# A change to a kernel

A Trainium2 kernel in raw Bass. Each change is traced through the code before it is run; then its result is given, and at the end why.

## The inputs

From the reference program:

~~~python
kernel_name = 'mk_decoder_postln_d1_seqx_r8_4e7def'
~~~

The reference program's inputs, by name, type and shape:

~~~text
x: float32 [128, 64, 128]
ctx_1024: float32 [128, 64, 128]
L0_attn_Wq: float32 [128, 128]
L0_attn_bq: float32 [128]
L0_attn_Wk: float32 [128, 128]
L0_attn_bk: float32 [128]
L0_attn_Wv: float32 [128, 128]
L0_attn_bv: float32 [128]
L0_attn_Wg: float32 [128, 128]
L0_attn_bg: float32 [128]
L0_attn_Wo: float32 [128, 128]
L0_attn_bo: float32 [128]
L0_attn_gamma: float32 [128]
L0_attn_beta: float32 [128]
L0_xattn_wq_w: float32 [128, 128]
L0_xattn_wq_b: float32 [128]
L0_xattn_wk_w: float32 [128, 128]
L0_xattn_wk_b: float32 [128]
L0_xattn_wv_w: float32 [128, 128]
L0_xattn_wv_b: float32 [128]
L0_xattn_wo_w: float32 [128, 128]
L0_xattn_wo_b: float32 [128]
L0_ffn_w_qkv: float32 [128, 384]
L0_ffn_w_o: float32 [128, 128]
L0_ffn_g1: float32 [128]
L0_ffn_b1: float32 [128]
L0_ffn_wg: float32 [128, 8]
L0_ffn_w1: float32 [8, 128, 512]
L0_ffn_bb1: float32 [8, 512]
L0_ffn_w2: float32 [8, 512, 128]
L0_ffn_bb2: float32 [8, 128]
L0_ffn_g2: float32 [128]
L0_ffn_b2: float32 [128]
~~~

## The kernel

This version passes the check below. Parts that the changes do not touch are left out, as marked.

~~~python
from contextlib import ExitStack
import numpy as np
import concourse.bass as bass
from concourse import mybir
F32 = mybir.dt.float32
F16 = mybir.dt.float16
BF16 = mybir.dt.bfloat16
U32 = mybir.dt.uint32
ALU = mybir.AluOpType
ACT = mybir.ActivationFunctionType
AX_X = mybir.AxisListType.X
P = 128
S = 64
H = 16
DH = 8
GT = 4
GW = GT * P
EPS = 1e-5
SCALE = DH ** -0.5
E_N = 8
F_N = 512
FC = F_N // P
KINDS = ("ret", "cross", "self")
RW = P + 2
REGION = 66
SPARE = E_N - 1
TRASH = 2 * (E_N + SPARE) * P
COLS = ["a_bq", "a_bk", "a_bg", "a_gamma", "a_beta", "x_bq", "x_bk", "x_bv", "ones_row", "k_zero",
        *(f"slot{i}" for i in range(8))]
ROWS = ["a_bv", "a_bo", "x_bo", "g1", "b1", "g2", "b2"]
HEAD_ROWS = np.array([(8 * (p // 64) + p % 8) * DH + p // 8 % 8 for p in range(P)])
def shape_constants():
    ident = np.eye(P, dtype=np.float32)
    s = np.arange(P) % S
    diff = np.arange(S)[None, :] - s[:, None]
    decay = np.where(diff >= 0, np.power(np.float32(0.99), diff.astype(np.float32)), 0).astype(np.float32)
    decay = (decay * np.float32(SCALE)).astype(np.float32)
    mask_t = np.where(diff >= 0, 0, -1e30).astype(np.float32)
    mask_s = np.where(diff <= 0, 0, -1e30).astype(np.float32)
    ones_row = np.zeros(P, np.float32)
    ones_row[[6, 7, 70, 71]] = 1
    return ident, np.concatenate([decay, mask_t, mask_s], 1), ones_row
def routing_constants(tiles):
    f = np.float32
    p = np.arange(P)[:, None]
    ids = TRASH + 2 * (np.arange(tiles)[None] * P + p)
    pads = np.zeros((E_N + SPARE, P, RW), f)
    pads[:, :, P] = 2 * np.arange((E_N + SPARE) * P).reshape(-1, P)
    pads = pads.reshape(-1, RW)
    return {"const_ids": ids.astype(f), "const_tri": np.triu(np.ones((P, P), f), 1),
            "const_rev": (E_N - np.arange(E_N, dtype=f))[None], "const_steps": np.arange(tiles, dtype=f)[None] * P,
            "const_blocks": np.arange(2 * tiles + E_N, dtype=f)[None],
            "const_region": np.tile(np.arange(E_N, dtype=f) * REGION * P, 2 * GT)[None], "const_pads": pads,
            "const_rows": np.arange(1, 2 * tiles + E_N, dtype=f)[None] * P}
class Count:
    def __init__(self, sems, inc):
        self.sems, self.inc = sems, inc
    def of(self, i):
        return self.sems[i % len(self.sems)]
    def __call__(self, i):
        return self.sems[i % len(self.sems)], max(i // len(self.sems) + 1, 0) * self.inc
def build(nc, x, ctxt, wmats, cols, rows, const_ident, const_masks, const_ids, const_tri, const_rev, const_steps, const_blocks, const_region, const_pads, const_rows, wg, w1, bb1t, w2, bb2, out):
    T_N = x.shape[0] * x.shape[1]
    NT = T_N // P
    NG = NT // GT
# ... lines 66 to 68 left out
    def sb(name, shape, dt=F32):
        return in_ctx[-1].enter_context(nc.sbuf_tensor(name, shape, dt))
    def sems(name, n):
        return [ctx.enter_context(nc.semaphore(f"{name}{r}")) for r in range(n)]
    def count(name, inc=1, turns=1):
        return Count(sems(name, turns), inc)
# ... lines 75 to 77 left out
    ident = sb("ident", [P, P])
# ... lines 79 to 81 left out
    MT = 4
    NS = NT // MT
    U = 2 * NT
    NBLK = U + E_N - 1
    WW = 2 * F_N + FC + P
    W1, W2, B1, B2 = 0, F_N, 2 * F_N, 2 * F_N + FC
    buf = nc.dram_tensor("block_rows", ((E_N * REGION + 1 + SPARE) * P, RW), F32).ap()
    ydst = nc.dram_tensor("expert_rows", (TRASH + 2 * T_N, P), F32).ap()
# ... lines 90 to 114 left out
    W = sb("W", [P, wmats.shape[0], P])
# ... lines 116 to 130 left out
    V32 = sb("V32", [P, GW])
    Vh = [sb(f"Vh{p}", [P, GT, 8, 2 * DH + 1], F16) for p in range(3)]
# ... lines 133 to 139 left out
    O = [sb(f"O{p}", [P, GT, P]) for p in range(2)]
    OT = [sb(f"OT{p}", [P, GW]) for p in range(2)]
# ... lines 142 to 144 left out
    bank = ctx.enter_context(nc.psum_tensor("bank", [P, 8, 512], F32))
    S_BANK, T_BANK, PV_BANK = 0, 2, 4
    bankA, bankB = bank[:, 6, :], bank[:, 7, :]
    x2 = nc.dram_tensor("x2_scratch", (T_N, P), F32).ap()
    s_w, s_fill, s_set, s_bar, s_choice = (ctx.enter_context(nc.semaphore(n)) for n in (
# ... lines 150 to 157 left out
    f_xT, f_cT, f_G, f_Q, f_K, f_V, f_mT, f_OT, f_out = (count(f"f_{n}") for n in
                                                         ("xT", "cT", "G", "Q", "K", "V", "mT", "OT", "out"))
    f_xTs, f_cTs, f_gate, f_qh, f_kh, f_Vh, f_mTs, f_OTs, f_On, f_y, f_Kz = (count(f"f_{n}") for n in (
        "xTs", "cTs", "gate", "qh", "kh", "Vh", "mTs", "OTs", "On", "y", "Kz"))
    f_ql, f_kl, f_V32, f_Vl, f_r = (count(f"f_{n}") for n in ("ql", "kl", "V32", "Vl", "r"))
    f_st, f_mv = ([count(f"f_{n}{j}") for j in range(2)] for n in ("st", "mv"))
    f_xb, f_OTg = (count(f"f_{n}") for n in ("xb", "OTg"))
# ... lines 165 to 167 left out
    f_S, f_max, f_T, f_P, f_Pl, f_PV = (count(f"f_{n}") for n in ("S", "max", "T", "P", "Pl", "PV"))
    f_rd, f_O = count("f_rd"), count("f_O")
    def barrier():
        for e in (pe, dve, act, sp):
            e.drain().then_inc(s_bar, 1)
        for e in (pe, dve, act, pool, sp):
            e.wait_ge(s_bar, 4)
    l_ident, l_first, l_col, l_row, l_masks, l_others = (ctx.enter_context(nc.semaphore(n)) for n in (
        "l_ident", "l_first", "l_col", "l_row", "l_masks", "l_others"))
    xg = xf.rearrange("(q t p) d -> q p t d", t=GT, p=P)
    FIRST = 3
    def sp_rows(q):
        sp.dma_start(xs[:, q * GT:(q + 1) * GT, 0:P], xg[q]).then_inc(l_x.of(q), 16)
    by_row = wmats.rearrange("w p n -> p w n")
    sp.dma_start(ident[:, :], const_ident).then_inc(l_ident, 16)
    sp_rows(0)
    sp.dma_start(W[:, 0:5, :], by_row[:, 0:5, :]).then_inc(l_first, 16)
    sp.dma_start(col[:, :], cols).then_inc(l_col, 16)
    sp.dma_start(masks_f[:, :], const_masks).then_inc(l_masks, 16)
# ... lines 187 to 192 left out
    for b in [*Qz, *Kst, *mx, *Vh]:
        letters = " ".join("abc"[:len(b.shape) - 1])
        flat = b.ap() if len(b.shape) == 2 else b[tuple([slice(None)] * len(b.shape))].rearrange(f"p {letters} -> p ({letters})")
        engine = (pool, dve)[settings % 2]
        engine.memset(flat, 1.0 if b in Vh else 0.0).then_inc(s_set, 1)
        settings += 1
    pool.memset(minus_half[:, :], -0.5).then_inc(s_set, 1)
# ... lines 200 to 208 left out
    for p in range(2):
        flat = Kst[p][:, :, :].rearrange("p j t -> p (j t)")
        dve.tensor_scalar(flat, flat, ones_k, None, ALU.add).then_inc(s_set, 1)
    dve.tensor_copy(ident16[:, :], ident[:, :]).then_inc(s_set, 1)
    dve.tensor_copy(identb[:, :], ident[:, :]).then_inc(s_set, 1)
    dve.tensor_copy(masks_b[:, :, :].rearrange("p m s -> p (m s)"), masks_f[:, S:]).then_inc(s_set, 1)
    settings += 5
# ... lines 216 to 221 left out
    CHOICE = 12
# ... lines 223 to 232 left out
    def sp_mixture(j):
        if j < len(mixture):
            sp.dma_start(*mixture[j]).then_inc(s_w, 16)
        else:
            sp.dma_start(buf[(E_N * REGION + 1) * P:, :], const_pads[E_N * P:, :]).then_inc(s_fill, 16)
            sp.dma_start(buf[0:E_N * REGION * P, :].rearrange("(e r) w -> e r w", e=E_N)[:, 0:P, :],
                         const_pads[0:E_N * P, :].rearrange("(e p) w -> e p w", p=P)).then_inc(s_fill, 16)
    LS, LT = 5, 10
    GROUPS = 3 * NG
    TILES = GROUPS * GT
    END = TILES + 30
    def kind(g):
        return KINDS[g // NG]
    def column(name):
        return col[:, COLS.index(name):COLS.index(name) + 1]
    def brow(name):
        return row[:, ROWS.index(name), :].unsqueeze(1).broadcast_to([P, GT, P])
    def weights_of(g):
        w0 = {"ret": 0, "cross": 5, "self": 9}[kind(g)]
        return {n: W[:, w0 + j, :] for j, n in enumerate("QKVOG") if n != "G" or kind(g) == "ret"}
    def tiles_of(g):
        return xs[:, g % NG * GT:(g % NG + 1) * GT, 0:P]
    def group_rows(ap, g):
        return ap.rearrange("(q t p) d -> q p t d", t=GT, p=P)[g % NG]
    def upper(n):
        return P32[n % 2][:, :].bitcast(BF16)[:, 1::2]
    def softmaxed(g):
        return g - NG
    def routed(g):
        return g - 2 * NG
    def last(g):
        return 2 * NG <= g < GROUPS
    def begun(g):
        return 0 <= g < GROUPS
    def sp_load_context(g):
        sp.wait_ge(*f_cT(g - NG - 2))
        sp.dma_start(cg[g % 2][:, :, :], group_rows(ctxf, g)).then_inc(l_c.of(g - NG), 16)
    def sp_stack(g):
        sp.wait_ge(*f_T(GT * (g - 2) + GT - 1))
        sp.wait_ge(*f_ql(g))
        for i in range(2):
            for term, q in enumerate((qh, qh, ql)):
                sp.dma_start(Qz[g % 2][2 * term + i:P:8, i, :, :], q[g % 2][i:P:2, :]).then_inc(l_Q.of(g), 16)
        sp.wait_ge(*f_kl(g))
        for i in range(2):
            for term, k in enumerate((kh, kl, kh)):
                sp.dma_start(Kst[g % 2][2 * term + i:P:8, :, :], k[g % 2][i:P:2, :]).then_inc(l_K.of(g), 16)
    def sp_maxima(g):
        m = softmaxed(g)
        sp.wait_ge(*f_T(GT * (g - 2) + GT - 1))
        sp.wait_ge(*f_mTs(m))
        for i in range(2):
            sp.dma_start(Qz[g % 2][6 + i:P:64, i, :, :], mT[m % 2][8 * i:8 * i + 8, :]).then_inc(l_M.of(m), 16)
    def sp_store(g):
        if kind(g) == "cross":
            sp.wait_ge(*f_y(g))
            sp.dma_start(group_rows(x2, g), tiles_of(g)).then_inc(l_x2.of(g - NG), 16)
    def sp_slot(s):
        g, k = s // GT, s % GT
        if k == 0:
            if begun(g + 1) and kind(g + 1) == "cross":
                sp_load_context(g + 1)
        if k == 1 and begun(g - 2) and kind(g - 2) != "ret":
            sp_maxima(g - 2)
        if k == 1 and begun(g - 6):
            sp_store(g - 6)
        if k == 2 and begun(g - 1):
            if g == 1:
                sp.wait_ge(s_set, settings)
            sp_stack(g - 1)
        if k == 3 and FIRST <= g + FIRST < NG:
            sp_rows(g + FIRST)
        if NG <= s <= NG + len(mixture):
            sp_mixture(s - NG)
    def pe_scores(n):
        g, t, m = n // GT, n % GT, n - NG * GT
        if t == 0:
            pe.wait_ge(*f_qh(g))
            pe.wait_ge(*f_Kz(softmaxed(g)))
        pe.wait_ge(*f_max(m - 1))
        causal = kind(g) == "self"
        if causal:
            for r in range(2):
                pe.matmul(bank[:, S_BANK + r, :], identb[:, :], mask_s.unsqueeze(1).broadcast_to([P, 8, S]), start=True, stop=False)
        for b in range(2):
            at = t * P + b * S
            for r in range(2):
                i = pe.matmul(bank[64 * b:64 * b + 64, S_BANK + r, :], qh[g % 2][64 * r:64 * r + 64, at:at + S],
                              Kz[g % 2][64 * r:64 * r + 64, :, at:at + S], start=not causal, stop=True)
        i.then_inc(f_S.of(m), 1)
    def pe_weights(n):
        g, t = n // GT, n % GT
        if n == 0:
            pe.wait_ge(s_set, settings)
        if t == 0:
            pe.wait_ge(*l_Q(g))
            pe.wait_ge(*l_K(g))
            if kind(g) != "ret":
                pe.wait_ge(*l_M(softmaxed(g)))
        pe.wait_ge(*f_P(n - 1))
        causal = kind(g) == "self"
        if causal:
            for r in range(2):
                pe.matmul(bank[:, T_BANK + r, :], identb[:, :], mask_t.unsqueeze(1).broadcast_to([P, 8, S]), start=True, stop=False)
        for j in range(4):
            for b in range(2):
                at = t * P + b * S
                for r in range(2):
                    i = pe.matmul(bank[64 * b:64 * b + 64, T_BANK + r, j * P:(j + 1) * P],
                                  Kst[g % 2][64 * r:64 * r + 64, j, at:at + S],
                                  Qz[g % 2][64 * r:64 * r + 64, :, j, at:at + S], start=not causal,
                                  stop=not causal or j == 3)
        i.then_inc(f_T.of(n), 1)
    def pe_sums(n):
        g, t = n // GT, n % GT
        nv = 2 * DH if kind(g) == "ret" else 2 * DH + 1
        if t == 0:
            pe.wait_ge(*f_Vl(g))
        if t % 2 == 0:
            pe.wait_ge(*f_O(n // 2 - 1))
        pe.wait_ge(*f_Pl(n))
        up, lo = upper(n), Plo[n % 2]
        for c in range(8):
            cs = slice(c * P, (c + 1) * P)
            for b in range(2):
                rows_b = slice(64 * b, 64 * b + 64)
                at = (t % 2) * 256 + c * 32
                o = bank[:, PV_BANK + b, at:at + nv]
                pe.matmul(o, up[rows_b, cs], Vh[g % 3][rows_b, t, c, 0:nv], start=True, stop=False)
                pe.matmul(o, lo[rows_b, cs], Vh[g % 3][rows_b, t, c, 0:nv], start=False, stop=False)
                i = pe.matmul(o[:, 0:2 * DH], up[rows_b, cs], Vl[g % 3][rows_b, t, c, :], start=False, stop=True)
        i.then_inc(f_PV.of(n), 1)
    def pe_turn(o, v):
        for t in range(GT):
            i = pe.transpose(o[:, t * P:(t + 1) * P], v[:, t, :], ident[:, :])
        return i
    def pe_first(g, k):
        w = weights_of(g)
        source = cT if kind(g) == "cross" else xT
        if k == 0:
            pe.wait_ge(*f_ql(g - 1))
            if kind(g) == "ret":
                pe.wait_ge(*l_x(g))
            else:
                pe.wait_ge(*f_y(g - NG))
            pe_turn(bankA, tiles_of(g)).then_inc(f_xT.of(g), 1)
        if k == 1:
            pe.wait_ge(*f_xTs(g))
            if g in (0, NG):
                pe.wait_ge(*((l_others, 32) if g else (l_first, 16)))
            if kind(g) == "ret":
                pe.matmul(bankA, w["G"], xT[g % 2][:, :], start=True, stop=True).then_inc(f_G.of(g), 1)
            if kind(g) == "cross":
                pe.wait_ge(*l_c(g - NG))
                pe_turn(bankA, cg[g % 2]).then_inc(f_cT.of(g - NG), 1)
        if k == 2:
            if kind(g) == "ret":
                pe.wait_ge(*f_gate(g))
            if kind(g) == "cross":
                pe.wait_ge(*f_cTs(g - NG))
            if kind(g) == "self" and last(g - 6):
                pe.wait_ge(*f_lgs(routed(g - 6)))
            pe.matmul(bankA, w["K"], source[g % 2][:, :], start=True, stop=True).then_inc(f_K.of(g), 1)
        if k == 3:
            pe.wait_ge(*f_kl(g))
            pe.matmul(bankA, w["Q"], xT[g % 2][:, :], start=True, stop=True).then_inc(f_Q.of(g), 1)
    def pe_turn_rows(i):
        g = i + 2 * NG + 6
        if begun(g):
            pe.wait_ge(*f_xTs(g))
        else:
            pe.wait_ge(*f_ql(GROUPS - 1))
        pe.wait_ge(*f_lgs(i - 1))
        pe.wait_ge(*f_h(i))
        pe_turn(bankA, tiles_of(i)).then_inc(f_hT.of(i), 1)
    def pe_router(i):
        if i < NG:
            pe.wait_ge(*f_hTs(i))
        else:
            pe.wait_ge(*f_lgs(i - 1))
        if i >= 1:
            own = chosen[(i - 1) % 2]
            pe.wait_ge(s_choice, 3 + CHOICE * i)
            o = bankA[:, GT * E_N:3 * GT * E_N]
            pe.matmul(o, onesb[0:1, :], regionb[:, :], start=True, stop=False)
            pe.matmul(o, trib[:, :], own[:, 0:2 * GT, :].rearrange("p u e -> p (u e)"), start=False, stop=False)
            for d in range(1, 2 * GT):
                pe.matmul(o[:, d * E_N:], onesb[:, :], own[:, 0:2 * GT - d, :].rearrange("p u e -> p (u e)"),
                          start=False, stop=False)
            j = pe.matmul(o, onesb[:, :], own[:, 2 * GT:, :].broadcast_to([P, 2 * GT, E_N]), start=False, stop=True)
        if i < NG:
            for t in range(GT):
                j = pe.matmul(bankA[:, t * E_N:(t + 1) * E_N], cT[i % 2][:, t * P:(t + 1) * P], wg_sb[:, :], start=True, stop=True)
        j.then_inc(f_lg.of(i), 1)
    def pe_second(g, k):
        if k == 0 and begun(g - 2) and kind(g - 2) != "ret":
            m = softmaxed(g - 2)
            pe.wait_ge(*f_max(GT * m + GT - 1))
            if begun(g - 1):
                pe.wait_ge(*f_Vl(g - 1))
            pe.wait_ge(*f_mTs(m - 1))
            for t in range(GT):
                i = pe.matmul(bankB[0:32, t * P:(t + 1) * P], mx[m % 2][:, t, :], ident16[:, :], start=True, stop=True)
            i.then_inc(f_mT.of(m), 1)
        if k == 1 and begun(g - 4):
            if begun(g - 1):
                pe.wait_ge(*f_Vl(g - 1))
            else:
                pe.wait_ge(*f_r(g - 5))
            if begun(g - 2) and kind(g - 2) != "ret":
                pe.wait_ge(*f_mTs(softmaxed(g - 2)))
            if kind(g - 4) == "ret":
                pe.wait_ge(*f_On(g - 4))
            else:
                pe.wait_ge(*f_O(2 * (g - 4) + 1))
            pe_turn(bankB, O[g % 2]).then_inc(f_OT.of(g - 4), 1)
        if k == 2 and begun(g - 4):
            pe.wait_ge(*f_OTs(g - 4))
            if kind(g - 4) == "ret":
                pe.wait_ge(*f_OTg(g - 4))
            for t in range(GT):
                i = pe.matmul(bankB[:, t * P:(t + 1) * P], OT[g % 2][:, t * P:(t + 1) * P], weights_of(g - 4)["O"],
                              start=True, stop=True)
            i.then_inc(f_out.of(g - 4), 1)
        if k == 3 and begun(g):
            if begun(g - 1):
                pe.wait_ge(*f_Vl(g - 1))
            if begun(g - 2) and kind(g - 2) != "ret":
                pe.wait_ge(*f_mTs(softmaxed(g - 2)))
            if begun(g - 4):
                pe.wait_ge(*f_r(g - 4))
            source = cT if kind(g) == "cross" else xT
            for t in range(GT):
                i = pe.matmul(bankB[:, t * P:(t + 1) * P], source[g % 2][:, t * P:(t + 1) * P], weights_of(g)["V"],
                              start=True, stop=True)
            i.then_inc(f_V.of(g), 1)
    def pe_slot(s):
        g, k = s // GT, s % GT
        if NG * GT <= s - LS < TILES:
            pe_scores(s - LS)
        if begun(g):
            pe_first(g, k)
        if k == 1 and last(g - 6) and s - LT - 1 < TILES:
            pe_turn_rows(routed(g - 6))
        if 0 <= s - LT < TILES:
            pe_weights(s - LT)
        if 0 <= s - LT - 1 < TILES:
            pe_sums(s - LT - 1)
        if k == 1 and (last(g - 6) or last(g - 7)) and s - LT - 1 < TILES:
            pe_router(routed(g - 6))
        pe_second(g, k)
        if s - LT - 1 >= TILES:
            if k == 1 and last(g - 6):
                pe_turn_rows(routed(g - 6))
            if k == 1 and (last(g - 6) or last(g - 7)):
                pe_router(routed(g - 6))
    def act_first(g, k):
        kd = kind(g)
        if k == 0:
            act.wait_ge(*f_V(g - 2))
            act.wait_ge(*f_Q(g - 2))
            act.wait_ge(*f_xT(g))
            act.copy(xT[g % 2][:, :], bankA).then_inc(f_xTs.of(g), 1)
        if k == 1 and kd == "ret":
# ... lines 497 to 514 left out
    def act_key_blocks(g, slots):
        m = softmaxed(g)
        if m >= 2:
            act.wait_ge(*f_S(GT * (m - 2) + GT - 1))
        act.wait_ge(*f_kh(g))
        for slot in slots:
            i = act.activation(Kz[g % 2][:, slot, :], kh[g % 2][:, :], ACT.Identity, scale=column(f"slot{slot}"))
        return i
    def act_values(g):
        if g == 0:
            act.wait_ge(s_set, settings)
        act.wait_ge(*f_PV(GT * (g - 3) + GT - 1))
        if kind(g) == "ret":
            act.wait_ge(*f_V32(g))
            v = V32[:, :]
        else:
            act.wait_ge(*f_V(g))
            v = bankB
        act.copy(Vh[g % 3][:, :, :, 0:2 * DH].rearrange("p t c e -> p (t c) e"),
                 v.rearrange("p (c e) -> p c e", e=2 * DH)).then_inc(f_Vh.of(g), 1)
    def act_maxima(g):
        m = softmaxed(g)
        act.wait_ge(*l_M(m - 2))
        act.wait_ge(*f_mT(m))
        act.copy(mT[m % 2][:, :], bankB[0:32, :]).then_inc(f_mTs.of(m), 1)
    def act_turned(g):
        act.wait_ge(*f_out(g - 2))
        act.wait_ge(*f_OT(g))
        if kind(g) == "ret":
            act.activation(OT[g % 2][:, :], bankB, ACT.Identity, bias=column("a_beta"), scale=column("a_gamma")).then_inc(f_OTs.of(g), 1)
        else:
            act.activation(OT[g % 2][:, :], bankB, ACT.Identity,
                           bias=column("x_bv" if kind(g) == "cross" else "k_zero")).then_inc(f_OTs.of(g), 1)
    def act_turned_rows(i):
        act.wait_ge(*f_lg(i - 2))
        act.wait_ge(*f_hT(i))
        act.copy(cT[i % 2][:, :], bankA).then_inc(f_hTs.of(i), 1)
    def act_weights(n):
        act.wait_ge(*f_T(n))
        act.wait_ge(*f_PV(n - 2))
        act.activation(P32[n % 2][:, :], bank[:, T_BANK:T_BANK + 2, :].rearrange("p r n -> p (r n)"), ACT.Exp,
                       scale=SCALE).then_inc(f_P.of(n), 1)
    def act_normalise(j, g, v):
        act.wait_ge(*f_nm[j](g))
        for t in range(GT):
            i = act.activation(v[:, t, :], v[:, t, :], ACT.Identity, bias=nmr[j][g % 2][:, t, :], scale=rstd[j][g % 2][:, t, :])
        return i
    def act_slot(s):
        g, k = s // GT, s % GT
        if k == 0 and begun(g - 1):
            act_values(g - 1)
        if k == 1 and begun(g - 2) and kind(g - 2) != "ret":
            act_maxima(g - 2)
        if k == 2 and begun(g - 4):
            act_turned(g - 4)
        if k == 1 and last(g - 6):
            act_turned_rows(routed(g - 6))
        if begun(g):
            act_first(g, k)
        if NG * GT <= s - LT < TILES:
            act_weights(s - LT)
        if k == 2 and begun(g) and kind(g) != "ret":
            act_key_blocks(g, range(0, 4))
        if k == 3 and begun(g) and kind(g) != "ret":
            act_key_blocks(g, range(4, 8)).then_inc(f_Kz.of(softmaxed(g)), 1)
        if k == 0 and begun(g - 4) and kind(g - 4) == "ret":
            act_normalise(0, g - 4, O[g % 2]).then_inc(f_On.of(g - 4), 1)
        if k == 0 and begun(g - 6) and not last(g - 6):
            act_normalise(1, g - 6, tiles_of(g - 6)).then_inc(f_y.of(g - 6), 1)
        if k == 0 and last(g - 5):
            act_normalise(1, g - 5, tiles_of(g - 5)).then_inc(f_y.of(g - 5), 1)
    def pool_low(n):
        pool.wait_ge(*f_P(n))
        pool.wait_ge(*f_PV(n - 2))
        pool.tensor_tensor(Plo[n % 2][:, :], P32[n % 2][:, :], upper(n), ALU.subtract).then_inc(f_Pl.of(n), 1)
    def pool_rescale(j, g):
        p = g % 2
        pool.wait_ge(*(f_On, f_y)[j](g - 2))
        pool.wait_ge(*f_mv[j](g))
        pool.tensor_scalar(ve[j][p][:, :, 0], mv[j][p][:, :, 1], EPS, None, ALU.add).then_inc(f_ve[j].of(g), 1)
        pool.tensor_scalar(mv[j][p][:, :, 0], mv[j][p][:, :, 0], -1.0, None, ALU.mult)
        pool.wait_ge(*f_ve[j](g))
        pool.tensor_tensor(rstd[j][p][:, :, 0], ve[j][p][:, :, 0], minus_half[:, :], ALU.pow).then_inc(f_rs[j].of(g), 1)
        pool.wait_ge(*f_rs[j](g))
        pool.tensor_tensor(nmr[j][p][:, :, 0], mv[j][p][:, :, 0], rstd[j][p][:, :, 0], ALU.mult).then_inc(f_nm[j].of(g), 1)
    def pool_dispatch(i, t):
        pool.wait_ge(s_fill, 2 * 16)
        pool.wait_ge(*f_slots(i))
        for c in range(2):
            u = 2 * t + c
            pool.indirect_dma_start(buf[:, :], bass.IndirectOffsetOnAxis(slots[i % 2][:, u:u + 1], 0), xs[:, i * GT + t, :],
                                    None).then_inc(l_rows.of(i), 16)
    def pool_slot(s):
        g, k = s // GT, s % GT
        if k == 1 and begun(g) and kind(g) != "self":
            pool.wait_ge(*f_xT(g))
            pool.tensor_tensor(tiles_of(g), tiles_of(g), brow("a_bo" if kind(g) == "ret" else "x_bo"), ALU.add).then_inc(f_xb.of(g), 1)
        if k == 2 and begun(g - 4) and kind(g - 4) == "ret":
            pool.wait_ge(*f_OTs(g - 4))
            pool.tensor_tensor(OT[g % 2][:, :], OT[g % 2][:, :], gate[(g - 4) % 5][:, :], ALU.mult).then_inc(f_OTg.of(g - 4), 1)
        if k == 0 and last(g - 5):
            pool_rescale(1, g - 5)
        if 0 <= s - LT < TILES:
            pool_low(s - LT)
        if k == 3 and begun(g - 3) and kind(g - 3) == "ret":
            pool_rescale(0, g - 3)
        if k == 1 and begun(g - 5) and not last(g - 5):
            pool_rescale(1, g - 5)
        i = routed((s - 2) // GT - 7)
        if 0 <= i < NG:
            pool_dispatch(i, (s - 2) % GT)
    def dve_maxima(n):
        m = n - NG * GT
        dve.wait_ge(*f_mT(m // GT - 2))
        dve.wait_ge(*f_S(m))
        columns = mx[m // GT % 2][:, n % GT, 0:H].rearrange("p (i r j) -> p r j i", i=2, r=2)
        dve.tensor_reduce(columns, bank[:, S_BANK:S_BANK + 2, :].rearrange("p r (j i k) -> p r j i k", i=2, k=S),
                          AX_X, ALU.max, negate=True).then_inc(f_max.of(m), 1)
    def dve_low(g, ready, slots_free, low, high, bias, done):
        dve.wait_ge(*slots_free)
        dve.wait_ge(*ready(g))
        dve.scalar_tensor_tensor(out=low[g % 2][:, :], in0=bankA, scalar=column(bias), in1=high[g % 2][:, :],
                                 op0=ALU.add, op1=ALU.subtract).then_inc(done.of(g), 1)
    def dve_values(g):
        vh = Vh[g % 3][:, :, :, 0:2 * DH].rearrange("p t c e -> p (t c) e")
        v = bankB
        if kind(g) == "ret":
            dve.wait_ge(*f_V(g))
            dve.tensor_tensor(V32[:, :].rearrange("p (t d) -> p t d", d=P), bankB.rearrange("p (t d) -> p t d", d=P), brow("a_bv"),
                              ALU.add).then_inc(f_V32.of(g), 1)
            v = V32[:, :]
        dve.wait_ge(*f_Vh(g))
        dve.tensor_tensor(Vl[g % 3][:, :, :, :].rearrange("p t c e -> p (t c) e"), v.rearrange("p (c e) -> p c e", e=2 * DH),
                          vh, ALU.subtract).then_inc(f_Vl.of(g), 1)
    def dve_decayed(n):
        dve.wait_ge(*f_T(n))
        dve.wait_ge(*f_PV(n - 2))
        dve.tensor_tensor(P32[n % 2][:, :].rearrange("p (h k) -> p h k", k=S),
                          bank[:, T_BANK:T_BANK + 2, :].rearrange("p r (h k) -> p (r h) k", k=S),
                          decay.unsqueeze(1).broadcast_to([P, H, S]), ALU.mult).then_inc(f_P.of(n), 1)
    def dve_results(n):
        g, pair = n // GT, n // 2
        pv = bank[:, PV_BANK:PV_BANK + 2, :].rearrange("p b (t c e) -> p b t c e", t=2, e=32)
        rd = rden[pair % 2]
        dve.wait_ge(*f_OT(g - 2))
        dve.wait_ge(*f_PV(n))
        if kind(g) != "ret":
            m = pair - 2 * NG
            dve.reciprocal(rd[:, :, :, :], pv[:, :, :, :, 2 * DH]).then_inc(f_rd.of(m), 1)
            dve.wait_ge(*f_rd(m))
        t0 = pair % 2 * 2
        ov = O[g % 2][:, t0:t0 + 2, :].rearrange("p t (c i e) -> p t c i e", i=2, e=DH)
        for b in range(2):
            for i2 in range(2):
                half = slice(64 * i2, 64 * i2 + 64)
                o = ov[64 * b:64 * b + 64, :, :, i2, :]
                a = pv[half, b, :, :, i2 * DH:(i2 + 1) * DH]
                if kind(g) == "ret":
                    i = dve.tensor_copy(o, a)
                else:
                    i = dve.tensor_tensor(o, a, rd[half, b, :, :].unsqueeze(3).broadcast_to([64, 2, 8, DH]), ALU.mult)
        i.then_inc(f_O.of(pair), 1)
    def dve_scalars(j, g, v):
        p = g % 2
        dve.wait_ge(*f_nm[j](g - 2))
        for t in range(GT):
            i = dve.bn_stats(st[j][p][:, t, :], v[:, t, :])
        i.then_inc(f_st[j].of(g), 1)
        dve.wait_ge(*f_st[j](g))
        for t in range(GT):
            i = dve.bn_aggr(mv[j][p][:, t, :], st[j][p][:, t, :])
        i.then_inc(f_mv[j].of(g), 1)
    def dve_residual(g):
        dve.wait_ge(*f_out(g))
        if kind(g) == "self":
            dve.wait_ge(*l_x2(g - 2 * NG))
        else:
            dve.wait_ge(*f_xb(g))
        dve.tensor_tensor(tiles_of(g), bankB.rearrange("p (t d) -> p t d", d=P), tiles_of(g), ALU.add).then_inc(f_r.of(g), 1)
    def dve_affine(g):
        i = routed(g)
        dve.wait_ge(*f_y(g))
        dve.tensor_tensor(tiles_of(g), tiles_of(g), brow("g1"), ALU.mult).then_inc(f_hg.of(i), 1)
        dve.wait_ge(*f_hg(i))
        dve.tensor_tensor(tiles_of(g), tiles_of(g), brow("b1"), ALU.add).then_inc(f_h.of(i), 1)
    rev_b = rev[:, :].unsqueeze(1).broadcast_to([P, GT, E_N])
    def dve_routing_constants():
        dve.wait_ge(s_w, 16 * len(mixture))
        dve.tensor_copy(trib[:, :], tri[:, :]).then_inc(s_choice, 1)
        dve.tensor_copy(regionb[:, :], region[:, :]).then_inc(s_choice, 1)
        dve.tensor_copy(xs[:, :, P], ids[:, :]).then_inc(s_choice, 1)
    def dve_router(i):
# ... lines 707 to 714 left out
        if i >= 1:
            dve.wait_ge(*l_rows(i - 3))
            dve.wait_ge(*f_spread(i - 1))
            dve.tensor_reduce(place[:, :], places[:, :, :], AX_X, ALU.add).then_inc(f_place.of(i - 1), 1)
            dve.wait_ge(*f_place(i - 1))
            dve.tensor_scalar(slots[(i - 1) % 2][:, :], place[:, :], float(P), None, ALU.add).then_inc(f_slots.of(i - 1), 1)
    def dve_choose(i, c):
        n = 3 + i * (CHOICE) + 6 * c
# ... lines 723 to 729 left out
                          ALU.is_equal).then_inc(s_choice, 1)
        dve.wait_ge(s_choice, n + 2)
        dve.tensor_tensor(pr[:, :, :], eq[:, :, :], rev_b, ALU.mult).then_inc(s_choice, 1)
        dve.wait_ge(s_choice, n + 3)
        dve.tensor_reduce(best, pr[:, :, :], AX_X, ALU.max).then_inc(s_choice, 1)
        dve.wait_ge(s_choice, n + 4)
        dve.tensor_tensor(mine, rev_b, best.unsqueeze(2).broadcast_to([P, GT, E_N]), ALU.is_equal).then_inc(s_choice, 1)
        dve.wait_ge(s_choice, n + 5)
        if c == 0:
            dve.scalar_tensor_tensor(out=lg2[:, :, :], in0=mine, scalar=-1e30, in1=lg[:, :, :],
                                     op0=ALU.mult, op1=ALU.add).then_inc(s_choice, 1)
            dve.wait_ge(s_choice, n + 6)
        else:
            with nc.allow_low_precision(reason="counts of at most 2 * NT, which bfloat16 holds exactly"):
                dve.tensor_reduce(chosen[(i + 1) % 2][:, 2 * GT, :], chosen[i % 2][:, :, :].rearrange("p u e -> p e u"), AX_X,
                                  ALU.add).then_inc(s_choice, 1)
    def dve_slot(s):
        g, k = s // GT, s % GT
        if k == 0 and begun(g - 1):
            dve_values(g - 1)
        if k == 3 and begun(g - 4):
            dve_residual(g - 4)
        if NG * GT <= s - LS < TILES:
            dve_maxima(s - LS)
        if k == 3 and begun(g):
            dve_low(g, f_qh, l_Q(g - 2), ql, qh, {"ret": "a_bq", "cross": "x_bq", "self": "k_zero"}[kind(g)], f_ql)
        if k == 2 and begun(g):
            dve_low(g, f_kh, l_K(g - 2), kl, kh, {"ret": "a_bk", "cross": "x_bk", "self": "k_zero"}[kind(g)], f_kl)
        if 0 <= s - LT < NG * GT:
            dve_decayed(s - LT)
        if 0 <= s - LT - 1 < TILES and (s - LT - 1) % 2:
            dve_results(s - LT - 1)
        if k == 2 and begun(g - 3) and kind(g - 3) == "ret":
            dve.wait_ge(*f_O(2 * (g - 3) + 1))
            dve_scalars(0, g - 3, O[(g - 3) % 2])
        if k == 1 and begun(g - 5) and not last(g - 5):
            dve.wait_ge(*f_r(g - 5))
            dve_scalars(1, g - 5, tiles_of(g - 5))
        if k == 3 and last(g - 4):
            dve.wait_ge(*f_r(g - 4))
            dve_scalars(1, g - 4, tiles_of(g - 4))
        if s == 2 * NG * GT:
            dve_routing_constants()
        if k == 1 and last(g - 5) and s - LT - 1 < TILES:
            dve_affine(g - 5)
        if k == 1 and (last(g - 6) or last(g - 7)):
            dve_router(routed(g - 6))
        if k == 1 and last(g - 5) and s - LT - 1 >= TILES:
            dve_affine(g - 5)
        if k == 2 and last(g - 6):
            dve_choose(routed(g - 6), 0)
        if k == 0 and last(g - 7):
            dve_choose(routed(g - 7), 1)
    s_table = ctx.enter_context(nc.semaphore("s_table"))
    s_table_pe = ctx.enter_context(nc.semaphore("s_table_pe"))
    def pe_tables():
        pe.wait_ge(s_choice, 3 + CHOICE * NG)
        pe.matmul(bank[0:E_N, 0, 0:1], chosen[NG % 2][:, 2 * GT, :], onesb[:, 0:1], start=True, stop=True).then_inc(s_table_pe, 1)
        pe.wait_ge(s_table, 3)
        pe.matmul(bank[0:E_N, 1, 0:1], tri[0:E_N, 0:E_N], n_blocks[:, :], start=True, stop=True).then_inc(s_table_pe, 1)
        pe.wait_ge(s_table, 7)
        pe.matmul(bank[:, 2, 0:NBLK], ones8[:, :], past[:, 0:NBLK], start=True, stop=True)
        pe.matmul(bank[0:1, 3, 0:NBLK], ones8[0:1, 0:1], rows_at[:, :], start=True, stop=False)
        pe.matmul(bank[0:1, 3, 0:NBLK], step[:, :], past[:, 0:NBLK], start=False, stop=False)
        pe.matmul(bank[0:1, 3, 0:NBLK], less[:, :], past[:, 1:], start=False, stop=True).then_inc(s_table_pe, 1)
    def dve_tables():
        dve.wait_ge(s_table_pe, 1)
        dve.tensor_copy(cnt[:, :], bank[0:E_N, 0, 0:1]).then_inc(s_table, 1)
        dve.wait_ge(s_table, 1)
        dve.tensor_scalar(fuller[:, :], steps128[0:E_N, :], cnt[:, :], None, ALU.is_lt).then_inc(s_table, 1)
        dve.wait_ge(s_table, 2)
        dve.tensor_reduce(n_blocks[:, :], fuller[:, :], AX_X, ALU.add).then_inc(s_table, 1)
        dve.wait_ge(s_table, 3)
        dve.scalar_tensor_tensor(out=less[:, :], in0=n_blocks[:, :], scalar=-float(P), in1=cnt[:, :], op0=ALU.mult,
                                 op1=ALU.add).then_inc(s_table, 1)
        dve.tensor_scalar(step[:, :], cnt[:, :], -1.0, float(REGION * P), ALU.mult, ALU.add).then_inc(s_table, 1)
        dve.wait_ge(s_table_pe, 2)
        dve.tensor_tensor(end_block[:, :], bank[0:E_N, 1, 0:1], n_blocks[:, :], ALU.add).then_inc(s_table, 1)
        dve.wait_ge(s_table, 6)
        dve.tensor_scalar(past[:, :], blocks_row[0:E_N, :], end_block[:, :], None, ALU.is_ge).then_inc(s_table, 1)
        dve.wait_ge(s_table_pe, 3)
        dve.tensor_copy(row_of[:, :], bank[0:1, 3, 0:NBLK]).then_inc(s_table, 1)
        dve.tensor_scalar(expert_of[:, :], bank[:, 2, 0:NBLK], float(E_N - 1), None, ALU.min).then_inc(s_table, 1)
        dve.tensor_scalar(code[:, :], bank[:, 2, 0:NBLK], -1.0, float(E_N), ALU.mult, ALU.add).then_inc(s_table, 1)
    def attention():
        for s in range(END):
            sp_slot(s)
            pe_slot(s)
            act_slot(s)
            pool_slot(s)
            dve_slot(s)
        for i in range(NG - 4, NG):
            sp.wait_ge(*l_x2(i))
        pe_tables()
        dve_tables()
        barrier()
    def moe_phase(x_src, dst):
# ... lines 827 to 838 left out
        G = [sb(f"G{p}", [P, FC, P]) for p in range(4)]
# ... lines 840 to 847 left out
        s_dve, s_act = (ctx.enter_context(nc.semaphore(n)) for n in ("s_dve", "s_act"))
        def act_shares():
            act.wait_ge(s_dve, 1)
            act.activation(e12[:, :], d12[:, :], ACT.Exp).then_inc(s_act, 1)
        def dve_shares():
            dve.tensor_tensor(d12[:, :], m12[:, 1, :], m12[:, 0, :], ALU.subtract).then_inc(s_dve, 1)
            dve.wait_ge(s_act, 1)
            dve.tensor_scalar(s12[:, :], e12[:, :], 1.0, None, ALU.add).then_inc(s_dve, 1)
            dve.wait_ge(s_dve, 2)
            dve.reciprocal(wa[:, :], s12[:, :]).then_inc(s_dve, 1)
            dve.wait_ge(s_dve, 3)
            dve.tensor_tensor(wb[:, :], wa[:, :], e12[:, :], ALU.mult).then_inc(s_dve, 1)
            dve.wait_ge(s_dve, 4)
# ... lines 861 to 871 left out
        def sp_expert(s):
            sp.wait_ge(*b_xT(s - 4))
            sp.wait_ge(*b_ix(s - 4))
            first = sp.value_load(row_of[0:1, order[s]:order[s] + 1], min_val=0, max_val=(E_N * REGION + SPARE) * P)
            sp.dma_start(xrow[s % 4][:, :], buf[bass.ds(first, P), :]).then_inc(b_ld.of(s), 16)
        def pe_expert_turn(s):
            pe.wait_ge(*b_ld(s))
            pe.wait_ge(*b_xTs(s - 2))
            pe.transpose(bank[:, s % 2, 0:P], xrow[s % 4][:, 0:P], ident[:, :]).then_inc(b_xT.of(s), 1)
        def pe_expert_in(s):
            p, b = s % 2, s % 4
            pe.wait_ge(*b_xTs(s))
            pe.wait_ge(*b_we(s))
            pe.wait_ge(*b_g(s - 2))
            for c in range(FC):
                i = pe.matmul(bank[:, 2 + p, c * P:(c + 1) * P], we[b][:, W1 + c * P:W1 + (c + 1) * P],
                              hTb[p][:, :], start=True, stop=True)
            i.then_inc(b_z.of(s), 1)
        def pe_expert_out(s):
            p, b = s % 2, s % 4
            pe.wait_ge(*b_g(s))
            pe.wait_ge(*b_yo(s - 2))
            for c in range(FC):
                i = pe.matmul(bank[:, 4 + p, 0:P], G[b][:, c, :], we[b][:, W2 + c * P:W2 + (c + 1) * P],
                              start=c == 0, stop=c == FC - 1)
            i.then_inc(b_y.of(s), 1)
        def act_expert_turned(s):
            act.wait_ge(*b_z(s - 2))
            act.wait_ge(*b_xT(s))
            act.copy(hTb[s % 2][:, :], bank[:, s % 2, 0:P]).then_inc(b_xTs.of(s), 1)
        def act_expert(s):
            p, b = s % 2, s % 4
            act.wait_ge(*b_y(s - 4))
            act.wait_ge(*b_z(s))
            for c in range(FC):
                i = act.activation(G[b][:, c, :], bank[:, 2 + p, c * P:(c + 1) * P], ACT.Gelu_apprx_tanh,
                                   bias=we[b][:, B1 + c:B1 + c + 1])
            i.then_inc(b_g.of(s), 1)
        def dve_expert_weights(s):
            e = dve.value_load(expert_of[0:1, order[s]:order[s] + 1], min_val=0, max_val=E_N - 1)
            dve.wait_ge(*b_yo(s - 4))
            dve.wait_ge(*b_y(s - 4))
            dve.wait_ge(*b_g(s - 4))
            dve.tensor_copy(we[s % 4][:, :], wx[:, bass.ds(e, 1), :].rearrange("p o w -> p (o w)")).then_inc(b_we.of(s), 1)
        def dve_expert_out(s):
            p, b = s % 2, s % 4
            dve.wait_ge(*b_sc(s - 4))
            dve.wait_ge(*b_y(s))
            dve.tensor_tensor(yo[b][:, :], bank[:, 4 + p, 0:P], we[b][:, B2:B2 + P], ALU.add).then_inc(b_yo.of(s), 1)
        def dve_expert_rows(s):
            dve.wait_ge(*b_ld(s))
            dve.wait_ge(*b_sc(s - 4))
            dve.tensor_scalar(ix2[s % 4][:, :], xrow[s % 4][:, P + 1:P + 2], code[:, order[s]:order[s] + 1], xrow[s % 4][:, P:P + 1],
                               ALU.is_equal, ALU.add).then_inc(b_ix.of(s), 1)
        def pool_expert_out(s):
            pool.wait_ge(*b_ix(s))
            pool.wait_ge(*b_yo(s))
            pool.indirect_dma_start(ydst[:, :], bass.IndirectOffsetOnAxis(ix2[s % 4][:, :], 0), yo[s % 4][:, :],
                                    None).then_inc(b_sc.of(s), 16)
        x_ld = count("x_ld", 16, NS)
        x_b = count("x_b")
        def sp_x(q):
            sp.dma_start(x2b[:, q * MT:(q + 1) * MT, :], x_by_step[q]).then_inc(x_ld.of(q), 16)
        def dve_x(q):
            x_q = x2b[:, q * MT:(q + 1) * MT, :]
            dve.wait_ge(*x_ld(q))
            dve.tensor_tensor(x_q, x_q, brow("b2"), ALU.add).then_inc(x_b.of(q), 1)
        for s in range(NBLK + 3):
            if s % 8 == 0 and s // 8 < NS:
                sp_x(s // 8)
            if s < NBLK:
                dve_expert_weights(s)
                dve_expert_rows(s)
            if s % 8 == 6 and s // 8 < NS:
                dve_x(s // 8)
            if s >= 3:
                pe_expert_out(s - 3)
                dve_expert_out(s - 3)
                pool_expert_out(s - 3)
            if s < NBLK:
                sp_expert(s)
                pe_expert_turn(s)
                act_expert_turned(s)
            if 1 <= s <= NBLK:
                pe_expert_in(s - 1)
                act_expert(s - 1)
        for s in range(NBLK - 4, NBLK):
            sp.wait_ge(*b_sc(s))
        g_ld = count("g_ld", 16, 3)
        g_sto = count("g_sto", 16, 3)
        g_h, g_half, g_acc, g_st, g_mv, g_ve, g_pw, g_rs, g_t1, g_t2, g_t3, g_res = (count(f"g_{n_}") for n_ in (
            "h", "half", "acc", "st", "mv", "ve", "pw", "rs", "t1", "t2", "t3", "res"))
        y_by_step = ydst[TRASH:, :].rearrange("(q t p c) d -> q p t c d", t=MT, p=P, c=2)
        def acc(s):
            return bank[:, s % 4, :].rearrange("p (t d) -> p t d", d=P)
        def halves(q):
            return (0 if q < NS else MT), (2 * MT if q >= 3 else MT)
        def sp_combine_rows(s):
            sp.wait_ge(*g_acc(s - 3))
            sp.dma_start(y_t[s % 3][:, :, :, :], y_by_step[s]).then_inc(g_ld.of(s), 16)
        def sp_combine_store(s):
            sp.wait_ge(*g_res(s))
            sp.dma_start(o_by_step[s], res[s % 3][:, :, :]).then_inc(g_sto.of(s), 16)
        def pe_combine(s):
            if s == 0:
                pe.wait_ge(*b_yo(NBLK - 1))
            pe.wait_ge(*g_t1(s - 4))
            pe.matmul(acc(s), ident[:, :], xs[:, s * MT:(s + 1) * MT, 0:P], start=True, stop=True).then_inc(g_h.of(s), 1)
        def dve_mix(s):
            dve.wait_ge(*g_h(s))
            dve.wait_ge(*g_ld(s))
            for c, share, done in ((1, wa, g_half), (0, wb, g_acc)):
                for t in range(MT):
                    i = dve.scalar_tensor_tensor(out=acc(s)[:, t, :], in0=y_t[s % 3][:, t, c, :], scalar=share[:, s * MT + t:s * MT + t + 1],
                                                 in1=acc(s)[:, t, :], op0=ALU.mult, op1=ALU.add)
                i.then_inc(done.of(s), 1)
                dve.wait_ge(*done(s))
        def dve_moments(q):
# ... lines 990 to 993 left out
            for u in range(lo, hi):
                v = acc(q) if u < MT else t3[q % 3]
                i = dve.bn_stats(mst[q % 2][:, u, :], v[:, u % MT, :])
            i.then_inc(g_st.of(q), 1)
# ... lines 998 to 1001 left out
        def pool_rescale_last(q):
            lo, hi = halves(q)
            p = q % 2
            pool.wait_ge(*g_t1(min(q - 2, NS - 1)))
            pool.wait_ge(*g_res(q - 5))
            pool.wait_ge(*g_mv(q))
            pool.tensor_scalar(mve[p][:, lo:hi], mmv[p][:, lo:hi, 1], EPS, None, ALU.add).then_inc(g_ve.of(q), 1)
            pool.tensor_scalar(mmv[p][:, lo:hi, 0], mmv[p][:, lo:hi, 0], -1.0, None, ALU.mult)
            pool.wait_ge(*g_ve(q))
            pool.tensor_tensor(mrs[p][:, lo:hi], mve[p][:, lo:hi], mh8[:, lo:hi], ALU.pow).then_inc(g_pw.of(q), 1)
            pool.wait_ge(*g_pw(q))
            pool.tensor_tensor(nmr_m[p][:, lo:hi], mmv[p][:, lo:hi, 0], mrs[p][:, lo:hi], ALU.mult).then_inc(g_rs.of(q), 1)
        def pool_affine(s):
            pool.wait_ge(*g_t1(s))
            pool.tensor_tensor(t2[s % 3][:, :, :], t1[s % 3][:, :, :], brow("g2"), ALU.mult).then_inc(g_t2.of(s), 1)
            pool.wait_ge(*x_b(s))
            pool.wait_ge(*g_res(s - 3))
            pool.wait_ge(*g_t2(s))
            pool.tensor_tensor(t3[s % 3][:, :, :], t2[s % 3][:, :, :], x2b[:, s * MT:(s + 1) * MT, :], ALU.add).then_inc(g_t3.of(s), 1)
        def act_normed(q, j, o, v):
            for t in range(MT):
                u = j * MT + t
                i = act.activation(o[:, t, :], v[:, t, :], ACT.Identity, bias=nmr_m[q % 2][:, u:u + 1], scale=mrs[q % 2][:, u:u + 1])
            return i
        def act_first_norm(q):
            act.wait_ge(*g_t2(q - 3))
            act.wait_ge(*g_rs(q))
            act_normed(q, 0, t1[q % 3], acc(q)).then_inc(g_t1.of(q), 1)
        def act_last_norm(q):
            act.wait_ge(*g_sto(q - 6))
            act.wait_ge(*g_rs(q))
            act_normed(q, 1, res[q % 3], t3[q % 3]).then_inc(g_res.of(q - 3), 1)
# ... lines 1034 to 1056 left out
def lay_out(inputs):
    a = {k: np.asarray(v) for k, v in inputs.items()}
    A, X, N = (lambda n: a["L0_attn_" + n]), (lambda n: a["L0_xattn_" + n]), (lambda n: a["L0_ffn_" + n])
    ident, masks, ones_row = shape_constants()
# ... lines 1061 to 1071 left out
def kernel(**inputs):
    import concourse.bacc as _bacc
    from concourse.bass_utils import run_bass_kernel_spmd as _run
    nc = _bacc.Bacc("TRN2", target_bir_lowering=False, num_devices=1)
    arrays = lay_out(inputs)
    args = {n: nc.dram_tensor(n, a.shape, mybir.dt.from_np(a.dtype), kind="ExternalInput").ap()
            for n, a in arrays.items()}
    out = nc.dram_tensor("out", arrays["x"].shape, F32, kind="ExternalOutput").ap()
    build(nc, **args, out=out)
    r = _run(nc, [arrays], core_ids=[0])
    return r.results[0]["out"]
~~~

## The check

Each version is built for the chip and then run in the instruction-level simulator with its race detector on. The run must end, and the outputs must be finite and agree with the reference within bounds. A version can fail by a data race, a semaphore race, a deadlock, NaN or inf, wrong values, a read of memory that it has not written, or a refusal by the build. The simulator fills memory that was never written with NaN and refuses most reads of bytes that still belong to an earlier tile. The race detector takes semaphore waits and drains, with what follows from them, as order. Queue order serves between TensorE's matmuls and transposes, except in the row-tile case below; on another engine it does not order a compute instruction's write after an earlier compute instruction's read, whatever the distance. It also counts as data races, when nothing orders them, two engines on one PSUM bank and 32-partition quadrant, reads included; two matmuls from different row tiles of one tiling mode into one bank and quadrant; and two Pool instructions in which different Q7 cores both read or both write the same 16 partitions, the cores being counted from each operand's start partition. A wait on an engine's compute instruction covers its earlier compute instructions. Most reads of SBUF or PSUM bytes last written under another tensor's name are refused, padding included.

## Change 1, to the kernel above

~~~diff
--- before.py
+++ after.py
@@ -294,8 +294,8 @@
                 sp_load_context(g + 1)
         if k == 1 and begun(g - 2) and kind(g - 2) != "ret":
             sp_maxima(g - 2)
-        if k == 1 and begun(g - 6):
-            sp_store(g - 6)
+        if k == 0 and begun(g - 7):
+            sp_store(g - 7)
         if k == 2 and begun(g - 1):
             if g == 1:
                 sp.wait_ge(s_set, settings)
@@ -304,6 +304,9 @@
             sp_rows(g + FIRST)
         if NG <= s <= NG + len(mixture):
             sp_mixture(s - NG)
+    def pe_keep_clock(o, times):
+        for _ in range(times):
+            pe.matmul(o, ident[:, :], W[:, 0:4, :].rearrange("p w n -> p (w n)")[:, 0:o.shape[1]], start=True, stop=True)
     def pe_scores(n):
         g, t, m = n // GT, n % GT, n - NG * GT
         if t == 0:
@@ -324,6 +327,7 @@
         g, t = n // GT, n % GT
         if n == 0:
             pe.wait_ge(s_set, settings)
+            pe.wait_ge(l_first, 16)
         if t == 0:
             pe.wait_ge(*l_Q(g))
             pe.wait_ge(*l_K(g))
@@ -350,6 +354,9 @@
             pe.wait_ge(*f_Vl(g))
         if t % 2 == 0:
             pe.wait_ge(*f_O(n // 2 - 1))
+        if kind(g) == "ret":
+            for b in range(2):
+                pe_keep_clock(bank[:, PV_BANK + b, (t % 2) * 256:(t % 2) * 256 + 256], 1)
         pe.wait_ge(*f_Pl(n))
         up, lo = upper(n), Plo[n % 2]
         for c in range(8):
@@ -427,10 +434,11 @@
     def pe_second(g, k):
         if k == 0 and begun(g - 2) and kind(g - 2) != "ret":
             m = softmaxed(g - 2)
-            pe.wait_ge(*f_max(GT * m + GT - 1))
             if begun(g - 1):
                 pe.wait_ge(*f_Vl(g - 1))
             pe.wait_ge(*f_mTs(m - 1))
+            pe_keep_clock(bankB, 2)
+            pe.wait_ge(*f_max(GT * m + GT - 1))
             for t in range(GT):
                 i = pe.matmul(bankB[0:32, t * P:(t + 1) * P], mx[m % 2][:, t, :], ident16[:, :], start=True, stop=True)
             i.then_inc(f_mT.of(m), 1)
@@ -579,7 +587,7 @@
             act_key_blocks(g, range(4, 8)).then_inc(f_Kz.of(softmaxed(g)), 1)
         if k == 0 and begun(g - 4) and kind(g - 4) == "ret":
             act_normalise(0, g - 4, O[g % 2]).then_inc(f_On.of(g - 4), 1)
-        if k == 0 and begun(g - 6) and not last(g - 6):
+        if k == (0 if last(g - 5) else 2) and begun(g - 6) and not last(g - 6):
             act_normalise(1, g - 6, tiles_of(g - 6)).then_inc(f_y.of(g - 6), 1)
         if k == 0 and last(g - 5):
             act_normalise(1, g - 5, tiles_of(g - 5)).then_inc(f_y.of(g - 5), 1)
@@ -606,20 +614,20 @@
                                     None).then_inc(l_rows.of(i), 16)
     def pool_slot(s):
         g, k = s // GT, s % GT
-        if k == 1 and begun(g) and kind(g) != "self":
-            pool.wait_ge(*f_xT(g))
-            pool.tensor_tensor(tiles_of(g), tiles_of(g), brow("a_bo" if kind(g) == "ret" else "x_bo"), ALU.add).then_inc(f_xb.of(g), 1)
         if k == 2 and begun(g - 4) and kind(g - 4) == "ret":
             pool.wait_ge(*f_OTs(g - 4))
             pool.tensor_tensor(OT[g % 2][:, :], OT[g % 2][:, :], gate[(g - 4) % 5][:, :], ALU.mult).then_inc(f_OTg.of(g - 4), 1)
         if k == 0 and last(g - 5):
             pool_rescale(1, g - 5)
+        if k == 3 and begun(g - 3) and kind(g - 3) == "ret":
+            pool_rescale(0, g - 3)
         if 0 <= s - LT < TILES:
             pool_low(s - LT)
-        if k == 3 and begun(g - 3) and kind(g - 3) == "ret":
-            pool_rescale(0, g - 3)
         if k == 1 and begun(g - 5) and not last(g - 5):
             pool_rescale(1, g - 5)
+        if k == 1 and begun(g) and kind(g) != "self":
+            pool.wait_ge(*f_xT(g))
+            pool.tensor_tensor(tiles_of(g), tiles_of(g), brow("a_bo" if kind(g) == "ret" else "x_bo"), ALU.add).then_inc(f_xb.of(g), 1)
         i = routed((s - 2) // GT - 7)
         if 0 <= i < NG:
             pool_dispatch(i, (s - 2) % GT)
@@ -635,14 +643,14 @@
         dve.wait_ge(*ready(g))
         dve.scalar_tensor_tensor(out=low[g % 2][:, :], in0=bankA, scalar=column(bias), in1=high[g % 2][:, :],
                                  op0=ALU.add, op1=ALU.subtract).then_inc(done.of(g), 1)
-    def dve_values(g):
-        vh = Vh[g % 3][:, :, :, 0:2 * DH].rearrange("p t c e -> p (t c) e")
-        v = bankB
+    def dve_value_sums(g):
         if kind(g) == "ret":
             dve.wait_ge(*f_V(g))
             dve.tensor_tensor(V32[:, :].rearrange("p (t d) -> p t d", d=P), bankB.rearrange("p (t d) -> p t d", d=P), brow("a_bv"),
                               ALU.add).then_inc(f_V32.of(g), 1)
-            v = V32[:, :]
+    def dve_values(g):
+        vh = Vh[g % 3][:, :, :, 0:2 * DH].rearrange("p t c e -> p (t c) e")
+        v = V32[:, :] if kind(g) == "ret" else bankB
         dve.wait_ge(*f_Vh(g))
         dve.tensor_tensor(Vl[g % 3][:, :, :, :].rearrange("p t c e -> p (t c) e"), v.rearrange("p (c e) -> p c e", e=2 * DH),
                           vh, ALU.subtract).then_inc(f_Vl.of(g), 1)
@@ -745,18 +753,20 @@
                                   ALU.add).then_inc(s_choice, 1)
     def dve_slot(s):
         g, k = s // GT, s % GT
+        if NG * GT <= s - LS < TILES:
+            dve_maxima(s - LS)
+        if k == 0 and begun(g - 1):
+            dve_value_sums(g - 1)
+        if k == 3 and begun(g - 4):
+            dve_residual(g - 4)
+        if 0 <= s - LT < NG * GT:
+            dve_decayed(s - LT)
         if k == 0 and begun(g - 1):
             dve_values(g - 1)
-        if k == 3 and begun(g - 4):
-            dve_residual(g - 4)
-        if NG * GT <= s - LS < TILES:
-            dve_maxima(s - LS)
         if k == 3 and begun(g):
             dve_low(g, f_qh, l_Q(g - 2), ql, qh, {"ret": "a_bq", "cross": "x_bq", "self": "k_zero"}[kind(g)], f_ql)
         if k == 2 and begun(g):
             dve_low(g, f_kh, l_K(g - 2), kl, kh, {"ret": "a_bk", "cross": "x_bk", "self": "k_zero"}[kind(g)], f_kl)
-        if 0 <= s - LT < NG * GT:
-            dve_decayed(s - LT)
         if 0 <= s - LT - 1 < TILES and (s - LT - 1) % 2:
             dve_results(s - LT - 1)
         if k == 2 and begun(g - 3) and kind(g - 3) == "ret":
~~~

### Trace

1. Hunks in order.
- sp_slot: the cross store moves from k==1 of group slot G+6 to k==0 of G+7. It touches xs, x2, f_y, l_x2.
- `pe_keep_clock`: new fp32 matmuls of ident by W[:,0:4,:] into a given PSUM area.
- pe_weights: an added wait on l_first at n==0.
- pe_sums: for "ret", a 256-column filler in each of banks 4 and 5 before the f_Pl wait.
- pe_second k==0: two fillers into all of bankB (bank 7), and the f_max wait moves below them.
- act_slot: the y normalisation of non-last groups moves to k==2, except when last(g-5).
- pool_slot: the xb add moves to the end, and rescale(0) goes before pool_low.
- dve_values is split into value_sums and values.
- dve_slot: dve_maxima moves to the front, then value_sums, residual, decayed, values.

2. Sizes. REGION is 66, which fits NT = 64 plus two tiles, so NG = 16, GROUPS = 48, TILES = 192; where possible the steps below use GROUPS symbolically.

3. Store. Can store(G), at slot 4(G+7), wait on something later? `act_normalise(1, g - 6, ...)` gives y(G) at slot 4(G+6)+2, and y(2NG-1) at 4(2NG+5), both earlier. The first store is G=16, a middle one 24, the last 31 at group slot 38. The overwriter of those tiles, the self residual, has `dve.wait_ge(*l_x2(g - 2 * NG))`. Closed.

4. ACT order of f_y. At group slot 36, k=2, ACT emits y(30). At group slot 37, k=0, last(32) holds, so y(31) comes first and y(32) follows. The count stays in group order. The PE reader is `pe.wait_ge(*f_y(g - NG))` at slot 4(G+16), well after 4(G+6)+2, so no cycle forms with NG = 16. The Pool waits are f_y(g-2): rescale(1,32) at group slot 37 needs y(30) from 36, and rescale(1,33) at 38 needs y(31) from 37. Both are earlier.

5. Filler operands. ident is fp32 [128,128]; W[:,0:4,:] flattened gives 512 fp32 columns, of which 256 or 512 are used, so one output stays within a 2 KiB bank. Are the W bytes loaded? Slices 0 to 4 arrive under l_first, and `pe.wait_ge(l_first, 16)` in pe_weights(0), slot 10, precedes pe_sums(0), slot 11. The ident load is needed by the earlier transposes too; its wait is not in the printed lines, but pe_first(0,0) already transposes with ident, before any filler.

6. Filler in the PV banks. At t=0 it writes columns 0..255 of banks 4 and 5 after f_O of the previous pair, so DVE has finished reading. At t=1 it writes 256..511. The t=0 results in 0..255 keep their data, since start clears only bits and their groups have stopped. DVE reads the pair only after f_PV(n) of the odd tile. The real matmuls then begin with start=True and overwrite columns c*32 to c*32+15, the ones read for "ret". The filler uses all 128 rows while the sums use 64-row tiles. That is a different tiling mode, so the same-mode row-tile rule does not name this pair, and the PSUM page has matmul writes land in issue order. No fault found there.

7. Filler in bankB: who still reads bank 7 when it runs at slot 4g? In a middle trip, g=20, begun(19) holds, and `pe.wait_ge(*f_Vl(g - 1))` covers DVE's read of V(19), and through f_Vh ACT's read. The older residual(15) was covered by f_r(15) at slot k==3 of group slot 19. Good.
First trip g=18: the same waits apply, and f_mTs(-1) is trivial. Good.

8. Last trip: g = GROUPS+1 = 49, m=31, slot 196 = TILES+4. begun(48) is false, so the f_Vl wait is skipped. What was last in bank 7? At slot 194 (group 48, k=2), PE writes out(44): `i.then_inc(f_out.of(g - 4), 1)`. Its reader is dve_residual(44), at slot 195 (group 48, k=3): `dve.tensor_tensor(tiles_of(g), bankB...).then_inc(f_r.of(g), 1)`. At slot 195, pe_second's k==3 branch needs begun(48), false, so no f_r or other wait is issued there. At slot 196 the fillers have only `pe.wait_ge(*f_mTs(m - 1))`, f_mTs(30), given by ACT at slot 193.

9. Does another PE wait before the fillers cover residual(44)?
- pe_scores(191) at slot 196 waits f_max of tile 190. DVE issues dve_maxima(190) at slot 195. In the new dve_slot, maxima comes before residual in that slot, so this increment precedes residual(44) and does not cover it. In the old order residual came first.
- pe_weights(186) waits f_P(185), ACT at slot 195. t=2, so there is no l_Q wait.
- pe_sums(185) has t=1, so no f_O wait; kind is self, so no PV filler. f_Pl(185) is Pool at slot 195, before Pool's rescale(1,44) at slot 196.
- At slot 195, pe_sums(184) waits f_O(91), from dve_results(183) at DVE slot 194, before the residual.
- ACT's y(44) depends on the residual through f_r, f_mv and f_nm, but it comes after act_weights in slot 196, and no PE wait needs it this early.
- pe_turn_rows and pe_router run only at k==1.

10. The old code waited for f_max(GT*31+3), tile 191, whose maxima DVE issues at slot 196, after residual(44) of slot 195. That single wait protected bank 7, and the edit puts it after the two fillers. So a PE write of all of bank 7 stands unordered against DVE's read of out(44). It is a write after read, and also two engines on one bank and all quadrants. If the filler lands first, out(44) is also lost.

11. Remaining places. DVE: maxima(s-5) needs f_S from pe_scores, the first thing in PE's slot, whose waits are on earlier slots. decayed needs f_T(s-10) and f_PV(s-12), with no wait on later DVE work of that slot. values still waits f_Vh, and value_sums runs before it, giving f_V32 for ACT. Pool: rescale(0,g-3) at k=3 waits on mv of k=2, and pool_low then follows. xb still waits f_xT, and dve_residual still waits f_xb. The split loses no wait and no cycle appears. act_first, dve_router and dve_choose are partly left out; nothing above rests on their hidden lines.

12. Weighing: one fault is found, in the tail at g = GROUPS+1, where the bankB filler has no order with dve_residual(GROUPS-4). It exists on every schedule as a missing edge, and a detector that follows semaphores should report it before any output comparison. No deadlock or build refusal is met earlier. The forecast is a data race on PSUM bank 7.

Verdict before the run: it fails with a data race (chance of passing: 5 in 100).

### Result

The version failed with a data race.

~~~text
PsumBankConflict: PSUM bank conflict (core 0): PE WRITE(bank) and the earlier DVE READ(bank) both use PSUM bank 7, partitions 0-31, and nothing orders them: the earlier instruction is DVE instruction #1507 and engine PE is only synchronized with DVE instructions through #1506.
Prior Instruction I-22899 : DVE TensorTensor wait:S[l_x20]>=64 out=[dt.float32@xs_set+6240:[[8320, 128], [130, 4], [1, 128]]] in=[dt.float32@bank_set+3584:[[4096, 128], [1, 512]], dt.float32@xs_set+6240:[[8320, 128], [130, 4], [1, 128]]] op=AluOpType.add  update:S[f_r0]++1
Current Instruction I-22987 :  PE Matmult wait:S[f_mTs0]>=31 out=[dt.float32@bank_set+3584:[[4096, 128], [1, 512]]] in=[dt.float32@W_set:[[1664, 128], [1, 512]], dt.float32@ident_set:[[128, 128], [1, 128]]] start_tensor_calc=True stop_tensor_calc=True tile_size=(128, 128) tile_position=(0, 0) 
~~~

## Trying a fix

Steps 8 to 10 found it. The prior DVE add is `dve_residual(44)`: offset 6240 = 12 * 4 * 130. The current PE filler waits `f_mTs` >= 31, so m = 31, g = 49. Bank 7 needs `f_r(g - 5)` before the fillers whenever `begun(g - 1)` is false.

~~~diff
--- before.py
+++ after.py
@@ -437,4 +437,6 @@
             if begun(g - 1):
                 pe.wait_ge(*f_Vl(g - 1))
+            else:
+                pe.wait_ge(*f_r(g - 5))
             pe.wait_ge(*f_mTs(m - 1))
             pe_keep_clock(bankB, 2)
~~~

At g = 49 PE now waits for `f_r(44)`, which DVE gives in slot 195 from `f_out(44)` of slot 194, so the bank is read before the fillers and no cycle forms. Earlier trips keep `f_Vl(g - 1)`. The remaining risk is a fault behind the first one, in the reordered tail or in left-out lines; the recount of the V32, y and PV orders shows none. Chance of passing: 90 in 100.

The patched version passed the check.

The run confirms that `f_r(g - 5)` orders the bankB fillers after the residual's read; the patched version was not run on a chip. The patch cures the fault and keeps every part of the change. It gives up only the fillers' freedom to start before `dve_residual(44)` at g = 49. The branch is taken only there, and the printed lines show no other place to mend.

## Why change 1 failed

The PSUM page of the Trainium skill gives the rule: two engines on one bank and quadrant need order. Before the change both f_max waits covered the residual, that of `pe_scores(191)` because `dve_residual` preceded `dve_maxima` in slot 195. A chip is exposed too: an overlap raises `PSUM_COLLISION` and can spoil the read, and an early filler would overwrite out(44). How often it would strike was not run.

The trace in hindsight. Steps 8 and 9 decided it. Step 10 is false in "That single wait protected bank 7": in the old order residual(44) preceded maxima(190), so the f_max wait of `pe_scores(191)` covered it as well. Both the moved wait and the DVE reorder were needed to open the fault, though step 9 held the fact. Step 2's NT = 64 and NG = 16 is confirmed by the printed 8320/130 = 64. The run named no second fault, and the patched version keeps the PV fillers and the other moves.

To carry over. When a PE write is inserted ahead of an existing wait, or another engine's instructions are reordered, recheck at the tail trips, where `begun(...)` guards drop waits, which increment still covers that PSUM bank's last reader.
